# Attention operand staging regrouped by head group for fewer, larger loads, with the last tile of the first batch squared and split on the vector engine

A Trainium2 kernel in raw Bass, reviewed for correctness before it was run.

## The reference

~~~python
import numpy as np
import jax
import jax.numpy as jnp
def _softmax(x, axis=-1):
    return jax.nn.softmax(x, axis=axis)
def _gelu(x):
    return jax.nn.gelu(x, approximate=True)
def _silu(x):
    return jax.nn.silu(x)
def _sigmoid(x):
    return jax.nn.sigmoid(x)
def _layernorm(x, axis=-1, eps=1e-05):
    m = jnp.mean(x, axis=axis, keepdims=True)
    v = jnp.var(x, axis=axis, keepdims=True)
    return (x - m) / jnp.sqrt(v + eps)
def _scatter_add(tgt, idx, src, axis=0):
    return tgt.at[idx].add(src)
def _segment_sum(src, seg, n):
    return jax.ops.segment_sum(src, seg, n)
kernel_name = 'mk_macaron_d1_jaxref_r8_828cc2'
def setup_inputs(seed: int=0):
    np.random.seed(seed)
    _w = jnp.asarray
    def _L0_attn_setup():
        import jax, jax.numpy as jnp
        import numpy as np
        import math
        D_MODEL = 128
        N_HEADS = 16
        D_HEAD = D_MODEL // N_HEADS
        MAX_SEQ_LEN = 256
        BASE = 10000.0
        def _rope_tables(L):
            pos = jnp.arange(L, dtype=jnp.float32)[:, None]
            freqs = jnp.exp(-math.log(BASE) * jnp.arange(0, D_HEAD, 2, dtype=jnp.float32) / D_HEAD)
            angles = pos * freqs
            return (jnp.sin(angles), jnp.cos(angles))
        def _apply_rope(x, sin, cos):
            s = sin[None, :, None, :]
            c = cos[None, :, None, :]
            x_even, x_odd = (x[..., ::2], x[..., 1::2])
            rot_even = x_even * c - x_odd * s
            rot_odd = x_even * s + x_odd * c
            return jnp.stack([rot_even, rot_odd], axis=-1).reshape(x.shape)
        key = jax.random.key(seed)
        k0, k1, k2, k3, k4 = jax.random.split(key, 5)
        B, L = (2, 256)
        scale = 1.0 / math.sqrt(D_MODEL)
        return {'x': jax.random.normal(k0, (B, L, D_MODEL), dtype=jnp.float32), 'W_q': jax.random.normal(k1, (D_MODEL, D_MODEL), dtype=jnp.float32) * scale, 'W_k': jax.random.normal(k2, (D_MODEL, D_MODEL), dtype=jnp.float32) * scale, 'W_v': jax.random.normal(k3, (D_MODEL, D_MODEL), dtype=jnp.float32) * scale, 'W_o': jax.random.normal(k4, (D_MODEL, D_MODEL), dtype=jnp.float32) * scale}
    _L0_attn_in = _L0_attn_setup()
    def _L0_ffn_setup():
        import jax, jax.numpy as jnp
        import numpy as np
        BLOCK = 16
        _GRID = jnp.array([0.0, 0.5, 1.0, 1.5, 2.0, 3.0, 4.0, 6.0], dtype=jnp.float32)
        _MID = jnp.array([0.25, 0.75, 1.25, 1.75, 2.5, 3.5, 5.0], dtype=jnp.float32)
        def fp4_quant_dequant(x):
            shape = x.shape
            xb = x.reshape(shape[:-1] + (shape[-1] // BLOCK, BLOCK))
            scale = jnp.max(jnp.abs(xb), axis=-1, keepdims=True) / 6.0
            scale = jnp.maximum(scale, jnp.float32(1e-12))
            xn = xb / scale
            idx = jnp.searchsorted(_MID, jnp.abs(xn))
            q = _GRID[idx] * jnp.sign(xn) * scale
            return q.reshape(shape)
        def fp4_linear(x, w):
            xq = fp4_quant_dequant(x)
            wq = fp4_quant_dequant(w)
            return jnp.einsum('bsk,nk->bsn', xq, wq)
        key = jax.random.key(seed)
        k1, k2, k3, k4 = jax.random.split(key, 4)
        H, I = (128, 352)
        x = jax.random.normal(k1, (4, 512, H), dtype=jnp.float32)
        w_gate = jax.random.normal(k2, (I, H), dtype=jnp.float32) * 0.02
        w_up = jax.random.normal(k3, (I, H), dtype=jnp.float32) * 0.02
        w_down = jax.random.normal(k4, (H, I), dtype=jnp.float32) * 0.02
        return {'x': x, 'w_gate': w_gate, 'w_up': w_up, 'w_down': w_down}
    _L0_ffn_in = _L0_ffn_setup()
    _d = {'L0_attn_x': _L0_attn_in['x'], 'L0_attn_W_q': _L0_attn_in['W_q'], 'L0_attn_W_k': _L0_attn_in['W_k'], 'L0_attn_W_v': _L0_attn_in['W_v'], 'L0_attn_W_o': _L0_attn_in['W_o'], 'L0_ffn_w_gate': _L0_ffn_in['w_gate'], 'L0_ffn_w_up': _L0_ffn_in['w_up'], 'L0_ffn_w_down': _L0_ffn_in['w_down']}
    _x0 = _d['L0_attn_x']
    _d['L0_attn_x'] = jax.random.normal(jax.random.fold_in(jax.random.key(seed), 1), (2, 1024, 128), dtype=_x0.dtype)
    del _x0
    return _d
def reference(L0_attn_x, L0_attn_W_q, L0_attn_W_k, L0_attn_W_v, L0_attn_W_o, L0_ffn_w_gate, L0_ffn_w_up, L0_ffn_w_down):
    def _L0_attn_ref(x, W_q, W_k, W_v, W_o):
        import jax, jax.numpy as jnp
        import numpy as np
        import math
        D_MODEL = 128
        N_HEADS = 16
        D_HEAD = D_MODEL // N_HEADS
        MAX_SEQ_LEN = 256
        BASE = 10000.0
        def _rope_tables(L):
            pos = jnp.arange(L, dtype=jnp.float32)[:, None]
            freqs = jnp.exp(-math.log(BASE) * jnp.arange(0, D_HEAD, 2, dtype=jnp.float32) / D_HEAD)
            angles = pos * freqs
            return (jnp.sin(angles), jnp.cos(angles))
        def _apply_rope(x, sin, cos):
            s = sin[None, :, None, :]
            c = cos[None, :, None, :]
            x_even, x_odd = (x[..., ::2], x[..., 1::2])
            rot_even = x_even * c - x_odd * s
            rot_odd = x_even * s + x_odd * c
            return jnp.stack([rot_even, rot_odd], axis=-1).reshape(x.shape)
        B, L, _ = x.shape
        sin, cos = _rope_tables(L)
        q = (x @ W_q.T).reshape(B, L, N_HEADS, D_HEAD)
        k = (x @ W_k.T).reshape(B, L, N_HEADS, D_HEAD)
        v = (x @ W_v.T).reshape(B, L, N_HEADS, D_HEAD)
        q = _apply_rope(q, sin, cos)
        k = _apply_rope(k, sin, cos)
        scores = jnp.einsum('blhd,bshd->bhls', q, k) / math.sqrt(D_HEAD)
        weights = jax.nn.softmax(scores, axis=-1)
        out = jnp.einsum('bhls,bshd->blhd', weights, v).reshape(B, L, D_MODEL)
        return out @ W_o.T
    def _L0_ffn_ref(x, w_gate, w_up, w_down):
        import jax, jax.numpy as jnp
        import numpy as np
        BLOCK = 16
        _GRID = jnp.array([0.0, 0.5, 1.0, 1.5, 2.0, 3.0, 4.0, 6.0], dtype=jnp.float32)
        _MID = jnp.array([0.25, 0.75, 1.25, 1.75, 2.5, 3.5, 5.0], dtype=jnp.float32)
        def fp4_quant_dequant(x):
            shape = x.shape
            xb = x.reshape(shape[:-1] + (shape[-1] // BLOCK, BLOCK))
            scale = jnp.max(jnp.abs(xb), axis=-1, keepdims=True) / 6.0
            scale = jnp.maximum(scale, jnp.float32(1e-12))
            xn = xb / scale
            idx = jnp.searchsorted(_MID, jnp.abs(xn))
            q = _GRID[idx] * jnp.sign(xn) * scale
            return q.reshape(shape)
        def fp4_linear(x, w):
            xq = fp4_quant_dequant(x)
            wq = fp4_quant_dequant(w)
            return jnp.einsum('bsk,nk->bsn', xq, wq)
        gate = fp4_linear(x, w_gate)
        y = fp4_linear(x, w_up)
        h = jax.nn.silu(gate) * y
        return fp4_linear(h, w_down)
    x = L0_attn_x
    x = x + 0.5 * _L0_ffn_ref(_layernorm(x, axis=-1), L0_ffn_w_gate, L0_ffn_w_up, L0_ffn_w_down)
    x = x + _L0_attn_ref(_layernorm(x, axis=-1), L0_attn_W_q, L0_attn_W_k, L0_attn_W_v, L0_attn_W_o)
    x = x + 0.5 * _L0_ffn_ref(_layernorm(x, axis=-1), L0_ffn_w_gate, L0_ffn_w_up, L0_ffn_w_down)
    return x
_drawn_inputs = setup_inputs
def setup_inputs(seed=0):
    import zlib
    import numpy as np
    out = dict(_drawn_inputs(seed))
    spreads = {}
    factors = {'L0_ffn_w_gate': 5.542, 'L0_ffn_w_up': 5.279, 'L0_ffn_w_down': 5.291}
    for name, (base, spread) in spreads.items():
        noise = np.random.default_rng([zlib.crc32(name.encode()), seed]).standard_normal(out[name].shape)
        drawn = base * np.exp(spread * noise) if base else spread * noise
        out[name] = jnp.asarray(drawn.astype(out[name].dtype))
    for name, factor in factors.items():
        out[name] = (out[name] * factor).astype(out[name].dtype)
    return out
~~~

## The kernel before

This version passed the check below.

Parts that the change does not touch are left out, as marked.

~~~python
from contextlib import ExitStack
import numpy as np
import concourse.bass as bass
from concourse import mybir
ALU = mybir.AluOpType
ACT = mybir.ActivationFunctionType
AX = mybir.AxisListType
F32 = mybir.dt.float32
BF16 = mybir.dt.bfloat16
U32 = mybir.dt.uint32
I32 = mybir.dt.int32
P = 128
B, L, D = 2, 1024, 128
NT = L // P
H, DH = 16, 8
F = 352
QB = 16
G = 4
NG = H // G
FP = 88
FJ = 2 * F // FP
FK = [128, 128, F - 256]
QT = 4
QC = QT * P
SLOTS = 2
NS = 2
KR = 9 * DH
HR = 3 * DH
RT = H * HR // P
KS = KR + 3
VG = G * DH
VB = NG * NT * VG
EPS = 1e-5
SM_SCALE = 1.0 / float(np.sqrt(DH))
NORM_LIMIT = 28.0 * 2.0 / SM_SCALE
PRED = float(np.float32(1.0 - 2.0 ** -24))
EXP_BITS = 0x7F800000
HALF_BIT = 0x00400000
class Chain:
    def __init__(self, engine, sem):
        self.engine, self.sem, self.before, self.n = engine, sem, 0, 0
        engine.sem_clear(sem)
    def wait(self, lane=0):
        if self.n:
            self.engine.wait_ge(self.sem, self.before + lane + 1)
    def step(self, lanes, op):
        for k, lane in enumerate(lanes):
            self.wait(k)
            op(lane).then_inc(self.sem, 1)
        self.before, self.n = self.n, self.n + len(lanes)
def program(nc, x, wgu, wd, wqkv, wo, rope, ident, ident16, ones16, out):
    ctx = ExitStack()
    with ctx:
        def sb(name, shape, dt=F32):
            return ctx.enter_context(nc.sbuf_tensor(name, shape, dt))
        def sem(name):
            return ctx.enter_context(nc.semaphore(name))
        parts_dram = nc.dram_tensor("parts_dram", [2, B * H * HR, L], BF16, kind="Internal").ap()
        shift_dram = nc.dram_tensor("shift_dram", [3, B * H, L], BF16, kind="Internal").ap()
        X = sb("X", [P, (B * NT + 3) * D])
# ... lines 61 to 73 left out
        wscale = sb("wscale", [P, 2, 64])
        stats = sb("stats", [P, NS, 6])
        moments = sb("moments", [P, NS, 2])
        rstd = sb("rstd", [P, NS, 2])
        bscale = sb("bscale", [P, NS, 2, 32])
        xn = sb("xn", [P, NS, D])
        stats2 = sb("stats2", [P, NS, 6])
        moments2 = sb("moments2", [P, NS, 2])
        rstd2 = sb("rstd2", [P, NS, 2])
        xn2 = sb("xn2", [P, NS, D])
        magic_a = sb("magic_a", [P, NS, D])
        bscale_a = sb("bscale_a", [P, NS, 2, D // QB])
        magic = sb("magic", [P, NS, F])
        xT = sb("xT", [P, NS, D])
        xT2 = sb("xT2", [P, NS, D])
        th = sb("th", [P, NS, F])
        hq = sb("hq", [P, NS, F])
        hT = sb("hT", [P, NS, 3, D])
        qk_cos = sb("qk_cos", [P, NS, 2 * D])
        qk_sin = sb("qk_sin", [P, NS, 2 * D])
        rest = sb("rest", [P, NS, 2 * D])
        parts = sb("parts", [P, NS, 2 * H, 3, DH], BF16)
        shift16 = sb("shift16", [P, NS, H], BF16)
        partsT = sb("partsT", [P, B * NT, 2 * RT, P], BF16)
        shiftT = sb("shiftT", [H, B * NT, P], BF16)
        zeros16 = sb("zeros16", [B * H, L], BF16)
        norms = sb("norms", [P, B * NT, 2 * H])
        A_stage = sb("A_stage", [P, NS, D])
        V = sb("V", [P, B * VB])
        Kop = [sb(f"Kop{i}", [KS, G, L], BF16) for i in range(2)]
        Qop = [sb(f"Qop{i}", [KS, G, L], BF16) for i in range(2)]
        Vop = [sb(f"Vop{i}", [P, NT, G, 32]) for i in range(2)]
        prob = sb("prob", [P, 2, G, QC])
        Osb = sb("Osb", [P, 2, QC])
        rden = sb("rden", [P, 2, 4 * G])
        A = sb("A", [P, B * NT * D])
        norm_max = sb("norm_max", [P, B])
        norm_top = sb("norm_top", [1, B])
        by_maximum = sb("by_maximum", [1, B], I32)
        row_max = sb("row_max", [P, NT])
        row_max16 = sb("row_max16", [P, 3, NT], BF16)
        ps = [ctx.enter_context(nc.psum_tensor(f"ps{i}", [P, 2, 512], F32)) for i in range(4)]
        x_loaded, w_loaded, const_loaded = sem("x_loaded"), sem("w_loaded"), sem("const_loaded")
        w_chain, wq_ready, wT_psum, wT_copied = sem("w_chain"), sem("wq_ready"), sem("wT_psum"), sem("wT_copied")
        consts_set = sem("consts_set")
        a_chain, b_chain, c_chain, d_chain = sem("a_chain"), sem("b_chain"), sem("c_chain"), sem("d_chain")
        xn_ready = sem("xn_ready")
# ... lines 121 to 126 left out
        xn2_ready, xn2T_psum, xn2T_ready, qkv_ready = sem("xn2_ready"), sem("xn2T_psum"), sem("xn2T_ready"), sem("qkv_ready")
        qk_ready, v_copied, split_chain, parts_ready = sem("qk_ready"), sem("v_copied"), sem("split_chain"), sem("parts_ready")
        partsT_psum, partsT_ready, parts_stored = sem("partsT_psum"), sem("partsT_ready"), sem("parts_stored")
        ops_loaded, vop_ready = [sem("ops_loaded0"), sem("ops_loaded1")], sem("vop_ready")
        scores_ready, probs_ready, pv_done = sem("scores_ready"), sem("probs_ready"), sem("pv_done")
        o_copied, oT_psum, o_chain, attn_ready = sem("o_copied"), sem("oT_psum"), sem("o_chain"), sem("attn_ready")
        aT_psum, aT_ready, ao_ready = sem("aT_psum"), sem("aT_ready"), sem("ao_ready")
        out_stored = sem("out_stored")
        zeros_ready, rstd2_chain, staged = sem("zeros_ready"), sem("rstd2_chain"), sem("staged")
        squares_ready, norms_ready = sem("squares_ready"), sem("norms_ready")
        norm_max_ready, norm_maxT_psum, norm_top_ready = sem("norm_max_ready"), sem("norm_maxT_psum"), sem("norm_top_ready")
        choice_ready = sem("choice_ready")
        head_loaded = [sem(f"head_loaded{b}") for b in range(B)]
        head_scores = [sem(f"head_scores{b}") for b in range(B)]
        head_maxima = [sem(f"head_maxima{b}") for b in range(B)]
        head_split, head_stored = [sem(f"head_split{b}") for b in range(B)], [sem(f"head_stored{b}") for b in range(B)]
        head_chain = sem("head_chain")
        block = ctx.enter_context(nc.Block())
        def tile(at):
            return bass.ds(at * D, D)
        def copy_on(engine, out, in_):
            return engine.copy(out, in_) if engine is nc.scalar else engine.tensor_copy(out, in_)
        def quantise(v, chain, lanes, between=None):
            def blocks(t):
                return t.rearrange("p (b k) -> p b k", k=QB)
            def wide(a):
                return a.unsqueeze(2).to_broadcast([a.shape[0], a.shape[1], QB])
            chain.step(lanes, lambda a: v.tensor_reduce(a[2], blocks(a[0]), AX.X, ALU.max, apply_absolute_value=True))
            chain.step(lanes, lambda a: v.tensor_scalar(a[2], a[2], 1.0 / 6.0, a[6], ALU.mult, ALU.max))
            chain.step(lanes, lambda a: v.reciprocal(a[3], a[2]))
# ... lines 157 to 165 left out
            for k, a in enumerate(lanes):
                chain.wait(k)
                v.tensor_tensor(blocks(a[1]), blocks(a[4]), wide(a[2]), ALU.mult).then_inc(a[7], 1)
        def a_stats(v, at, s):
            c = Chain(v, a_chain)
# ... lines 171 to 180 left out
        def a_normalise(v, at, f, s):
            v.wait_ge(rstd_ready, f + 1)
            v.tensor_scalar(xn[:, s, :], X[:, tile(at)], moments[:, s, 0:1], rstd[:, s, 1:2],
                            ALU.subtract, ALU.mult).then_inc(xn_ready, 1)
        def a_quantise(v, at, f, s):
            c = Chain(v, a_chain)
            a_normalise(v, at, f, s)
            v.wait_ge(xn_ready, f + 1)
            quantise(v, c, [a_lane(s)])
        def pool_rstd(g, f, s, m, r, stats_ready, chain, ready):
            g.wait_ge(stats_ready, f + 1)
            g.tensor_tensor(r[:, s, 0:1], m[:, s, 1:2], eps[:, :], ALU.add).then_inc(chain, 1)
            g.wait_ge(chain, f + 1)
            g.tensor_tensor(r[:, s, 1:2], r[:, s, 0:1], minus_half[:, :], ALU.pow).then_inc(ready, 1)
        def a_transpose(pe, f, s, bank):
# ... lines 196 to 200 left out
        def a_gate(pe, f, s, bank):
            pe.wait_ge(xqT_ready, f + 1)
            pe.matmul(bank[:, 0:F], xT[:, s, :], wguT[:, 0:F], start=True, stop=True).then_inc(g_ready, 1)
        def a_up(pe, f, s, bank):
            pe.matmul(bank[:, 0:F], xT[:, s, :], wguT[:, F:2 * F], start=True, stop=True).then_inc(u_ready, 1)
        def b_tanh(a, f, s, bank):
            a.wait_ge(g_ready, f + 1)
            a.activation(th[:, s, :], bank[:, 0:F], ACT.Tanh, scale=0.5).then_inc(th_ready, 1)
        def b_products(v, c, f, s, banks):
# ... lines 210 to 213 left out
            c.wait()
            v.tensor_tensor(th[:, s, :], th[:, s, :], banks[:, 1, 0:F], ALU.mult).then_inc(gu_used, 1)
        def b_quantise(v, f, s, between=None):
            c = Chain(v, a_chain)
            v.wait_ge(gu_used, f + 1)
            quantise(v, c, [b_lane(s)], between)
        def b_hidden(v, f, s, banks):
            b_products(v, Chain(v, b_chain), f, s, banks)
            b_quantise(v, f, s)
        def ab_quantise(v, f, s, f2, s2, between=None):
            c = Chain(v, a_chain)
            v.wait_ge(gu_used, f + 1)
            v.wait_ge(xn_ready, f2 + 1)
            quantise(v, c, [b_lane(s), a_lane(s2)], between)
        def b_transpose(pe, f, s, bank):
            pe.wait_ge(hq_ready, f + 1)
            for k, kk in enumerate(FK):
                last = pe.transpose(bank[0:kk, k * P:(k + 1) * P], hq[:, s, k * P:k * P + kk], id32[:, :])
            last.then_inc(hT_psum, 1)
        def b_copy(e, f, s, bank):
            e.wait_ge(hT_psum, f + 1)
            copy_on(e, hT[:, s, 0:2, :], bank[:, 0:2 * P].rearrange("p (k n) -> p k n", k=2)).then_inc(hT_ready, 1)
            copy_on(e, hT[0:FK[2], s, 2, :], bank[0:FK[2], 2 * P:3 * P]).then_inc(hT_ready, 1)
        def b_down(pe, f, s, bank):
            pe.wait_ge(hT_ready, 2 * f + 2)
            for k, kk in enumerate(FK):
                last = pe.matmul(bank[:, 0:D], hT[0:kk, s, k, :], wdT[0:kk, k, :], start=(k == 0), stop=(k == 2))
            last.then_inc(y_ready, 1)
        def b_residual(v, at, f, bank):
            v.wait_ge(y_ready, f + 1)
# ... lines 244 to 251 left out
        def c_apply(v, at, f, s):
            v.wait_ge(rstd2_ready, f + 1)
            v.tensor_scalar(xn2[:, s, :], X[:, tile(at)], moments2[:, s, 0:1], rstd2[:, s, 1:2],
                            ALU.subtract, ALU.mult).then_inc(xn2_ready, 1)
        def c_transpose(pe, f, s, bank):
            pe.wait_ge(xn2_ready, f + 1)
# ... lines 258 to 261 left out
        def c_project(pe, f, s, bank):
            pe.wait_ge(xn2T_ready, f + 1)
            pe.matmul(bank[:, 0:3 * D], xT2[:, s, :], wqkv_sb[:, :], start=True, stop=True).then_inc(qkv_ready, 1)
        def d_rope(v, b, t, f, s, bank):
            c = Chain(v, d_chain)
# ... lines 267 to 270 left out
            def table(k, n):
                return rope_sb[:, bass.ds(t * 16 + k * half, n)].unsqueeze(1).to_broadcast([P, 2 * H, n])
            v.tensor_tensor(sin_part[:, :, 0, :], qk[:, :, 1, :], table(3, half), ALU.mult).then_inc(d_chain, 1)
            v.tensor_tensor(sin_part[:, :, 1, :], qk[:, :, 0, :], table(2, half), ALU.mult).then_inc(d_chain, 1)
            v.tensor_tensor(qk_cos[:, s, :].rearrange("p (h d) -> p h d", d=DH),
                            bank[:, 0:2 * D].rearrange("p (h d) -> p h d", d=DH), table(0, DH),
                            ALU.mult).then_inc(d_chain, 1)
            dst = V[:, bass.ds(b * VB, VB)].rearrange("p (g c) -> p g c", g=NG)[:, :, bass.ds(t * VG, VG)]
            v.tensor_copy(dst, bank[:, 2 * D:3 * D].rearrange("p (g c) -> p g c", g=NG)).then_inc(v_copied, 1)
            v.wait_ge(d_chain, 3)
            v.tensor_tensor(qk_cos[:, s, :], qk_cos[:, s, :], qk_sin[:, s, :], ALU.add).then_inc(qk_ready, 1)
        def d_norms(v, i, f, s):
            v.wait_ge(squares_ready, f + 1)
            v.tensor_reduce(norms[:, bass.ds(i, 1), :].rearrange("p a h -> p (a h)"),
                            qk_sin[:, s, :].rearrange("p (h d) -> p h d", d=DH), AX.X, ALU.add).then_inc(norms_ready, 1)
        def d_squares(g, f, s):
            g.wait_ge(qk_ready, f + 1)
            g.tensor_tensor(qk_sin[:, s, :], qk_cos[:, s, :], qk_cos[:, s, :], ALU.mult).then_inc(squares_ready, 1)
        def d_split(g, i, f, s, between=None):
            def part(k):
                return parts[:, s, :, k, :]
            def wide(t):
                return t[:, s, :].rearrange("p (h d) -> p h d", d=DH)
            c = Chain(g, split_chain)
            c.step([0], lambda _: g.tensor_copy(part(0), wide(qk_cos)))
            if between:
                between()
            c.step([0], lambda _: g.tensor_tensor(wide(rest), wide(qk_cos), part(0), ALU.subtract))
            c.step([0], lambda _: g.tensor_copy(part(1), wide(rest)))
            c.step([0], lambda _: g.tensor_tensor(wide(rest), wide(rest), part(1), ALU.subtract))
            c.wait()
            g.tensor_copy(part(2), wide(rest)).then_inc(parts_ready, 1)
            g.wait_ge(norms_ready, f + 1)
            g.tensor_tensor(shift16[:, s, :], norms[:, bass.ds(i, 1), 0:H].rearrange("p a h -> p (a h)"),
                            minus_half[:, 0:1].to_broadcast([P, H]), ALU.mult).then_inc(parts_ready, 1)
        def d_transpose(pe, f, s, bank):
            pe.wait_ge(parts_ready, 2 * f + 2)
            dst = bank.bitcast(BF16)
            rows = parts[:, s, :, :, :].rearrange("p h k d -> p (h k d)")
            for k in range(2 * RT):
                pe.transpose(dst[:, k * P:(k + 1) * P], rows[:, k * P:(k + 1) * P], id16[:, :])
            pe.transpose(dst[0:H, 2 * RT * P:(2 * RT + 1) * P], shift16[:, s, :], id16[:, :]).then_inc(partsT_psum, 1)
        def d_copy(a, i, f, bank):
            a.wait_ge(partsT_psum, f + 1)
            src = bank.bitcast(BF16)
            a.copy(partsT[:, bass.ds(i, 1), :, :].rearrange("p o k n -> p (o k) n"),
                   src[:, 0:2 * RT * P].rearrange("p (k n) -> p k n", n=P)).then_inc(partsT_ready, 1)
            a.copy(shiftT[:, bass.ds(i, 1), :].rearrange("p o n -> p (o n)"),
                   src[0:H, 2 * RT * P:(2 * RT + 1) * P]).then_inc(partsT_ready, 1)
        def d_store(sp, b, t, i):
            sp.wait_ge(partsT_ready, 2 * i + 2)
            cols = bass.ds(t * P, P)
            src = partsT[:, bass.ds(i, 1), :, :].rearrange("p o k n -> p (o k) n")
            for qk in range(2):
                dst = parts_dram[qk, bass.ds(b * (H * HR), H * HR), cols].rearrange("(k p) n -> p k n", p=P)
                sp.dma_start(dst, src[:, qk * RT:(qk + 1) * RT, :]).then_inc(parts_stored, 16)
            dst = shift_dram[0, bass.ds(b * H, H), cols]
            sp.dma_start(dst, shiftT[:, bass.ds(i, 1), :].rearrange("p o n -> p (o n)")).then_inc(parts_stored, 16)
        def w_stage(g, i, s):
            g.tensor_copy(A_stage[:, s, :], A[:, tile(i)]).then_inc(staged, 1)
        def w_transpose(pe, i, s, bank):
            pe.wait_ge(staged, i + 1)
            pe.transpose(bank[:, 0:P], A_stage[:, s, :], id32[:, :]).then_inc(aT_psum, 1)
        def w_copy(a, i, s, bank):
            a.wait_ge(aT_psum, i + 1)
            a.copy(xT2[:, s, :], bank[:, 0:P]).then_inc(aT_ready, 1)
        def w_project(pe, i, s, bank):
            pe.wait_ge(aT_ready, i + 1)
            pe.matmul(bank[:, 0:D], xT2[:, s, :], wo_sb[:, :], start=True, stop=True).then_inc(ao_ready, 1)
        def w_residual(v, at, i, s, bank):
            c = Chain(v, a_chain)
# ... lines 342 to 345 left out
            v.bn_aggr(moments[:, s, :], stats[:, s, :]).then_inc(moments_ready, 1)
        def over_tiles(engine, step, first, last):
            for t in range(first, 2):
                step(t, t % 2)
# ... lines 350 to 352 left out
        LAST_F = B * NT + NT + 2
        ATTN_FREE = 2
        UNITS = 2 * NG
        PER_LOOP = 4
        misc = ps[3]
        @block.sync
        def _(sp):
# ... lines 360 to 364 left out
            sp.dma_start(wd_sb[:, :], wd).then_inc(w_loaded, 16)
            sp.wait_ge(zeros_ready, 1)
            for k in range(1, 3):
                sp.dma_start(shift_dram[k], zeros16[:, :]).then_inc(parts_stored, 16)
            for par in range(2):
                sp.dma_start(Kop[par][KR:KS, :, :], ones16).then_inc(ops_loaded[par], 16)
            with sp.Fori(0, NT) as t:
                d_store(sp, 0, t, t)
            def load_group(n, par):
                def rows(qk, r0, count):
                    view = parts_dram[qk, bass.ds(n * (G * HR), G * HR), :]
                    return view.rearrange("(h r) n -> r h n", r=HR)[r0:r0 + count]
                for j in range(3):
                    sp.dma_start(Kop[par][j * HR:(j + 1) * HR, :, :], rows(1, 0, HR)).then_inc(ops_loaded[par], 16)
                    for i in range(3):
                        r0 = j * HR + i * DH
                        sp.dma_start(Qop[par][r0:r0 + DH, :, :], rows(0, j * DH, DH)).then_inc(ops_loaded[par], 16)
                sp.dma_start(Qop[par][KR:KS, :, :], shift_dram[:, bass.ds(n * G, G), :]).then_inc(ops_loaded[par], 16)
            def head_traffic(b, h):
                row = h * HR + b * (H * HR)
                sp.wait_ge(head_stored[b], h * 48 + 48)
                for j in range(3):
                    sp.dma_start(Kop[0][j * HR:(j + 1) * HR, 0, :],
                                 parts_dram[1, bass.ds(row, HR), :]).then_inc(head_loaded[b], 16)
                    for i in range(3):
                        r0 = j * HR + i * DH
                        sp.dma_start(Qop[0][r0:r0 + DH, 0, :],
                                     parts_dram[0, bass.ds(row + j * DH, DH), :]).then_inc(head_loaded[b], 16)
                sp.wait_ge(head_split[b], h + 1)
                for k in range(3):
                    dst = shift_dram[k, bass.ds(h + b * H, 1), :].rearrange("o (t p) -> p (o t)", p=P)
                    with nc.allow_non_contiguous_dma("the rare way"):
                        sp.dma_start(dst, row_max16[:, k, :]).then_inc(head_stored[b], 16)
            for b in range(B):
                sp.wait_ge(parts_stored, 32 + 48 * (b + 1) * NT)
                if b:
                    sp.wait_ge(ops_loaded[0], 16 + 16 * 13 * 3 * b)
                    sp.wait_ge(pv_done, SLOTS + (b * NG - 1) * 2 * NT)
                sp.wait_ge(choice_ready, b + 1)
                with sp.If(sp.value_load(by_maximum[0:1, b:b + 1]) > 0):
                    sp.sem_inc(head_stored[b], 48)
                    with sp.Fori(0, H) as h:
                        head_traffic(b, h)
                    sp.wait_ge(head_stored[b], 48 * (H + 1))
                for par in range(2):
                    if b:
                        sp.wait_ge(ops_loaded[par], 16 + 16 * 13 * 3 * b)
                        sp.wait_ge(pv_done, SLOTS + (b * NG - 1 + par) * 2 * NT)
                    load_group(b * NG + par, par)
                with sp.Fori(0, 2) as m:
                    for k in range(PER_LOOP):
                        if b == 0:
                            d_store(sp, 1, m * PER_LOOP + k, m * PER_LOOP + (NT + k))
                        if k % 2:
                            g0 = b * NG + k // 2
                            sp.wait_ge(pv_done, m * (4 * NT) + (SLOTS + (g0 + 1) * 2 * NT))
                            sp.wait_ge(ops_loaded[k // 2], m * (16 * 13) + (16 + 16 * 13 * (3 * b + 1)))
                            load_group(m * -2 + (g0 + 2), k // 2)
                if b == 1:
                    sp.wait_ge(x_updated, NT)
                    dst = out[0].rearrange("(p t) d -> p (t d)", t=NT)
                    sp.dma_start(dst[:, 0:(NT - 1) * D], X[:, D:NT * D]).then_inc(out_stored, 16)
                    sp.wait_ge(x_updated, NT + 1)
                    sp.dma_start(dst[:, (NT - 1) * D:NT * D], X[:, NT * D:(NT + 1) * D]).then_inc(out_stored, 16)
            dst = out[1].rearrange("(p t) d -> p (t d)", t=NT)
            with sp.Fori(0, NT) as t:
                sp.wait_ge(x_updated, t + (NT + 2))
                sp.dma_start(dst[:, bass.ds(t * D, D)], X[:, tile(t + (NT + 1))]).then_inc(out_stored, 16)
            sp.wait_ge(out_stored, 16 * (NT + 2))
            for par in range(2):
                sp.wait_ge(ops_loaded[par], 16 + 16 * 13 * 3 * B)
        @block.gpsimd
        def _(g):
            g.memset(zeros16[:, :], 0.0).then_inc(zeros_ready, 1)
            g.memset(minus_half[:, :], -0.5).then_inc(consts_set, 1)
            g.memset(eps[:, :], EPS).then_inc(consts_set, 1)
            g.memset(X[:, 0:D], 0.0).then_inc(consts_set, 1)
            g.memset(X[:, (B * NT + 1) * D:(B * NT + 3) * D], 0.0).then_inc(consts_set, 1)
            for par in range(2):
                g.memset(Vop[par][:, :, :, :], 1.0).then_inc(consts_set, 1)
            g.wait_ge(consts_set, 6)
            def rstd_1(f, s):
                pool_rstd(g, f, s, moments, rstd, moments_ready, rstd_chain, rstd_ready)
            def rstd_2(f, s):
                pool_rstd(g, f, s, moments2, rstd2, moments2_ready, rstd2_chain, rstd2_ready)
            for t in range(4):
                rstd_1(t, t % 2)
            rstd_2(0, 0)
            def tile_step(t, k, last=False):
                def between():
                    if not last:
                        rstd_1(t + 3, 1 - k)
                    rstd_2(t, k)
                d_squares(g, t - 1, 1 - k)
                d_split(g, t - 1, t - 1, 1 - k, between)
            over_tiles(g, tile_step, 1, NT - 2)
            tile_step(NT - 2, 0)
            for t in range(NT - 1, NT + 1):
                tile_step(t, t % 2, last=True)
            def group_v(n, par):
                g.wait_ge(pv_done, n * (2 * NT) + SLOTS)
                src = V[:, bass.ds(n * (NT * VG), NT * VG)].rearrange("p (t h d) -> p t h d", t=NT, h=G)
                g.tensor_copy(Vop[par][:, :, :, 0:DH], src).then_inc(vop_ready, 1)
            g.wait_ge(v_copied, NT)
            with g.Fori(0, 2) as m:
                for k in range(PER_LOOP):
                    if k % 2 == 0:
                        group_v(m * 2 + k // 2, k // 2)
                    U = m * PER_LOOP + k
                    d_squares(g, U + NT, k % 2)
                    rstd_1(U + (NT + 2), k % 2)
                    d_split(g, U + NT, U + NT, k % 2)
                    rstd_2(U + (NT + 1), (k + 1) % 2)
            g.wait_ge(v_copied, B * NT)
            g.wait_ge(attn_ready, ATTN_FREE + UNITS)
            with g.Fori(0, 2) as m:
                for k in range(PER_LOOP):
                    if k % 2 == 0:
                        group_v(m * 2 + (NG + k // 2), k // 2)
                    U = m * PER_LOOP + k
# ... lines 485 to 496 left out
        def _(v):
# ... lines 498 to 515 left out
            v.wait_ge(const_loaded, 16 * 5)
            def tile_step(t, k, first=False, last=False):
                ab_quantise(v, t, k, t + 2, k, between=None if first else lambda: c_apply(v, t, t - 1, 1 - k))
                if not first:
                    d_rope(v, 0, t - 1, t - 1, 1 - k, ps[2 + (1 - k)][:, 1, :])
                if not last:
                    a_stats(v, t + 4, 1 - k)
                b_products(v, Chain(v, b_chain), t + 1, 1 - k, ps[1 - k])
                c_normalise(v, t + 1, t, k, ps[k][:, 1, :])
                if not last:
                    a_normalise(v, t + 4, t + 3, 1 - k)
                if not first:
                    d_norms(v, t - 1, t - 1, 1 - k)
            tile_step(0, 0, first=True)
            over_tiles(v, tile_step, 1, NT - 2)
            tile_step(NT - 2, 0)
            tile_step(NT - 1, 1, last=True)
            b_quantise(v, NT, 0, between=lambda: c_apply(v, NT, NT - 1, 1))
            d_rope(v, 0, NT - 1, NT - 1, 1, ps[3][:, 1, :])
            d_norms(v, NT - 1, NT - 1, 1)
            c_normalise(v, NT + 1, NT, 0, ps[0][:, 1, :])
            def choose_shift(b):
                v.wait_ge(norms_ready, (b + 1) * NT)
                v.tensor_reduce(norm_max[:, b:b + 1], norms[:, b * NT:(b + 1) * NT, :], AX.XY,
                                ALU.max).then_inc(norm_max_ready, 1)
                v.wait_ge(norm_maxT_psum, b + 1)
                v.tensor_reduce(norm_top[:, b:b + 1], misc[0:1, 1, 0:P], AX.X, ALU.max).then_inc(norm_top_ready, 1)
                v.wait_ge(norm_top_ready, b + 1)
                v.tensor_scalar(by_maximum[:, b:b + 1], norm_top[:, b:b + 1], NORM_LIMIT, None,
                                ALU.is_gt).then_inc(choice_ready, 1)
                v.wait_ge(choice_ready, b + 1)
                with v.If(v.value_load(by_maximum[0:1, b:b + 1]) > 0):
                    with v.Fori(0, H) as h:
                        for t in range(NT):
                            v.wait_ge(head_scores[b], h * NT + (t + 1))
                            v.tensor_reduce(row_max[:, t:t + 1], ps[t % 2][:, :, :], AX.XY,
                                            ALU.max).then_inc(head_maxima[b], 1)
                        c = Chain(v, head_chain)
                        v.wait_ge(head_maxima[b], h * NT + NT)
                        c.step([0], lambda _: v.tensor_scalar(row_max[:, :], row_max[:, :], -1.0, None, ALU.mult))
                        for k in range(2):
                            c.step([0], lambda _: v.tensor_copy(row_max16[:, k, :], row_max[:, :]))
                            c.step([0], lambda _: v.tensor_tensor(row_max[:, :], row_max[:, :], row_max16[:, k, :],
                                                                  ALU.subtract))
                        c.wait()
                        v.tensor_copy(row_max16[:, 2, :], row_max[:, :]).then_inc(head_split[b], 1)
            choose_shift(0)
            def copy_o(u, qc):
                v.wait_ge(pv_done, u * NT + (SLOTS + NT))
                v.tensor_copy(Osb[:, qc, :], ps[2][:, qc, :]).then_inc(o_copied, 1)
            def divide(b, t0, grp, u, qc):
                v.wait_ge(oT_psum, u + 1)
                o = ps[2][:, qc, :].rearrange("p (t h c) -> p t h c", t=QT, h=G)
                rd = rden[:, qc, :].rearrange("p (t h o) -> p t h o", t=QT, o=1)
                v.reciprocal(rd, o[:, :, :, DH:DH + 1]).then_inc(o_chain, 1)
                v.wait_ge(o_chain, u + 1)
                dst = A[:, bass.ds(b * (NT * D) + qc * (QT * D), QT * D)].rearrange("p (t c) -> p t c", t=QT)
                dst = dst[:, :, bass.ds(grp * VG, VG)].rearrange("p t (h d) -> p t h d", h=G)
                v.tensor_tensor(dst, o[:, :, :, 0:DH], rd.to_broadcast([P, QT, G, DH]),
                                ALU.mult).then_inc(attn_ready, 1)
            with v.Fori(0, 2) as m:
                for k in range(PER_LOOP):
                    U = m * PER_LOOP + k
# ... lines 579 to 597 left out
            with v.Fori(0, 2) as m:
                for k in range(PER_LOOP):
                    U = m * PER_LOOP + k
# ... lines 601 to 640 left out
        def _(a):
# ... lines 642 to 653 left out
            b_tanh(a, 0, 0, ps[0][:, 0, :])
            def tile_step(t, k, first=0):
                a_copy(a, t + 1, 1 - k, ps[1 - k][:, 0, :])
                if first < 2:
# ... lines 658 to 677 left out
            with a.Fori(0, 2) as m:
                for k in range(PER_LOOP):
                    U = m * PER_LOOP + k
# ... lines 681 to 687 left out
            with a.Fori(0, 2) as m:
                for k in range(PER_LOOP):
                    U = m * PER_LOOP + k
# ... lines 691 to 719 left out
        def _(pe):
            pe.wait_ge(const_loaded, 16 * 5)
            pe.wait_ge(wq_ready, 1)
            for j in range(FJ):
                last = pe.transpose(ps[0][:, j // 4, (j % 4) * FP:(j % 4 + 1) * FP], wgu_sb[:, j * D:(j + 1) * D],
                                    id32[0:FP, 0:FP])
            last.then_inc(wT_psum, 1)
            pe.wait_ge(wq_ready, 2)
            for k, kk in enumerate(FK):
                last = pe.transpose(ps[1][0:kk, 0, k * P:(k + 1) * P], wd_sb[:, k * P:k * P + kk], id32[:, :])
            last.then_inc(wT_psum, 1)
            pe.wait_ge(wT_copied, 4)
            a_transpose(pe, 0, 0, ps[0][:, 0, :])
            a_gate(pe, 0, 0, ps[0][:, 0, :])
            a_up(pe, 0, 0, ps[0][:, 1, :])
            def tile_step(t, k, first=0):
                ab, ab1, cd, cd1 = ps[k], ps[1 - k], ps[2 + k], ps[2 + (1 - k)]
                a_transpose(pe, t + 1, 1 - k, ab1[:, 0, :])
# ... lines 738 to 749 left out
                b_down(pe, t, k, ab[:, 1, :])
            tile_step(0, 0, first=2)
            tile_step(1, 1, first=1)
            over_tiles(pe, tile_step, 2, NT)
            c_transpose(pe, NT - 1, 1, ps[3][:, 0, :])
            c_project(pe, NT - 1, 1, ps[3][:, 1, :])
# ... lines 756 to 760 left out
            pe.wait_ge(v_copied, NT)
            def choose_shift(b):
                pe.wait_ge(norm_max_ready, b + 1)
                pe.transpose(misc[0:1, 1, 0:P], norm_max[:, b:b + 1], id32[:, :]).then_inc(norm_maxT_psum, 1)
                pe.wait_ge(choice_ready, b + 1)
                with pe.If(pe.value_load(by_maximum[0:1, b:b + 1]) > 0):
                    with pe.Fori(0, H) as h:
                        pe.wait_ge(head_loaded[b], h * (16 * 12) + 16 * 12)
                        for t in range(NT):
                            if t >= 2:
                                pe.wait_ge(head_maxima[b], h * NT + (t - 1))
                            for q in range(2):
                                last = pe.matmul(ps[t % 2][:, q, :], Qop[0][0:KR, 0, t * P:(t + 1) * P],
                                                 Kop[0][0:KR, 0, q * QC:(q + 1) * QC], start=True, stop=True)
                            last.then_inc(head_scores[b], 1)
                    pe.wait_ge(head_maxima[b], H * NT)
            def scores(n0, k, st, pr):
                pe.wait_ge(probs_ready, n0 * (4 * NT) + (k * 2 * NT + 2 * st + pr + 1))
                for q in range(2):
                    j = 2 * pr + q
                    last = pe.matmul(ps[pr][:, q, :], Kop[k // 2][:, j, st * P:(st + 1) * P],
                                     Qop[k // 2][:, j, (k % 2) * QC:(k % 2 + 1) * QC], start=True, stop=True)
                last.then_inc(scores_ready, 1)
            def values(n0, k, st, pr):
                kk = (k % 2) * NT + st
# ... lines 786 to 790 left out
                for j in range(2 * pr, 2 * pr + 2):
                    last = pe.matmul(ps[2][32 * j:32 * j + 32, k % 2, :], Vop[k // 2][:, st, j, :],
                                     prob[:, kk % SLOTS, j, :], start=(st == 0), stop=(st == NT - 1))
                if pr:
                    last.then_inc(pv_done, 1)
            def turn(u, qc):
                pe.wait_ge(o_copied, u + 1)
                for k in range(QT):
                    last = pe.transpose(ps[2][:, qc, k * P:(k + 1) * P], Osb[:, qc, k * P:(k + 1) * P], id32[:, :])
                last.then_inc(oT_psum, 1)
            def attend(b, m, beside):
                n0 = m * 2 + b * NG
                for k in range(PER_LOOP):
                    if k % 2 == 0:
                        pe.wait_ge(ops_loaded[k // 2], m * (16 * 13) + (16 + 16 * 13 * (3 * b + 1)))
                    for st in range(NT):
                        for pr in range(2):
                            scores(n0, k, st, pr)
                            if st:
                                values(n0, k, st - 1, pr)
                            elif k:
# ... lines 812 to 821 left out
            pe.sem_inc(attn_ready, ATTN_FREE)
            with pe.Fori(0, 2) as m:
                def before(k, st):
                    c, sc = m * PER_LOOP + (k + NT), k % 2
# ... lines 826 to 906 left out
def kernel(L0_attn_x, L0_attn_W_q, L0_attn_W_k, L0_attn_W_v, L0_attn_W_o, L0_ffn_w_gate, L0_ffn_w_up, L0_ffn_w_down):
# ... lines 908 to 929 left out
    args = [nc.dram_tensor(k, a.shape, mybir.dt.from_np(a.dtype), kind="ExternalInput").ap() for k, a in arrays.items()]
    out = nc.dram_tensor("out", (B, L, D), F32, kind="ExternalOutput").ap()
# ... lines 932 to 935 left out
~~~

## The change

The bf16 parts of the rotated q and k are stored with the four heads of a group innermost, so one row index covers a contiguous run of four heads. A group then loads with five DMAs instead of thirteen, using a zero-step leading dimension to write the three copies. The rare row-maximum path works per group rather than per head. The last tile of batch 0 is squared and split on the vector engine instead of the slower gpsimd engine, which shortens the path to the first attention scores.

~~~diff
--- before.py
+++ after.py
@@ -26,8 +26,9 @@
 NS = 2
 KR = 9 * DH
 HR = 3 * DH
 RT = H * HR // P
+LOADS = 5
 KS = KR + 3
 VG = G * DH
 VB = NG * NT * VG
 EPS = 1e-5
@@ -91,9 +92,9 @@
         hT = sb("hT", [P, NS, 3, D])
         qk_cos = sb("qk_cos", [P, NS, 2 * D])
         qk_sin = sb("qk_sin", [P, NS, 2 * D])
         rest = sb("rest", [P, NS, 2 * D])
-        parts = sb("parts", [P, NS, 2 * H, 3, DH], BF16)
+        parts = sb("parts", [P, NS, 2 * NG, 3, DH, G], BF16)
         shift16 = sb("shift16", [P, NS, H], BF16)
         partsT = sb("partsT", [P, B * NT, 2 * RT, P], BF16)
         shiftT = sb("shiftT", [H, B * NT, P], BF16)
         zeros16 = sb("zeros16", [B * H, L], BF16)
@@ -109,10 +110,10 @@
         A = sb("A", [P, B * NT * D])
         norm_max = sb("norm_max", [P, B])
         norm_top = sb("norm_top", [1, B])
         by_maximum = sb("by_maximum", [1, B], I32)
-        row_max = sb("row_max", [P, NT])
-        row_max16 = sb("row_max16", [P, 3, NT], BF16)
+        row_max = sb("row_max", [P, G, NT])
+        row_max16 = sb("row_max16", [P, 3, G, NT], BF16)
         ps = [ctx.enter_context(nc.psum_tensor(f"ps{i}", [P, 2, 512], F32)) for i in range(4)]
         x_loaded, w_loaded, const_loaded = sem("x_loaded"), sem("w_loaded"), sem("const_loaded")
         w_chain, wq_ready, wT_psum, wT_copied = sem("w_chain"), sem("wq_ready"), sem("wT_psum"), sem("wT_copied")
         consts_set = sem("consts_set")
@@ -131,9 +132,9 @@
         scores_ready, probs_ready, pv_done = sem("scores_ready"), sem("probs_ready"), sem("pv_done")
         o_copied, oT_psum, o_chain, attn_ready = sem("o_copied"), sem("oT_psum"), sem("o_chain"), sem("attn_ready")
         aT_psum, aT_ready, ao_ready = sem("aT_psum"), sem("aT_ready"), sem("ao_ready")
         out_stored = sem("out_stored")
-        zeros_ready, rstd2_chain, staged = sem("zeros_ready"), sem("rstd2_chain"), sem("staged")
+        zeros_ready, rstd2_chain, last_split_chain, staged = sem("zeros_ready"), sem("rstd2_chain"), sem("last_split_chain"), sem("staged")
         squares_ready, norms_ready = sem("squares_ready"), sem("norms_ready")
         norm_max_ready, norm_maxT_psum, norm_top_ready = sem("norm_max_ready"), sem("norm_maxT_psum"), sem("norm_top_ready")
         choice_ready = sem("choice_ready")
         head_loaded = [sem(f"head_loaded{b}") for b in range(B)]
@@ -285,14 +286,14 @@
                             qk_sin[:, s, :].rearrange("p (h d) -> p h d", d=DH), AX.X, ALU.add).then_inc(norms_ready, 1)
         def d_squares(g, f, s):
             g.wait_ge(qk_ready, f + 1)
             g.tensor_tensor(qk_sin[:, s, :], qk_cos[:, s, :], qk_cos[:, s, :], ALU.mult).then_inc(squares_ready, 1)
-        def d_split(g, i, f, s, between=None):
+        def d_split(g, i, f, s, between=None, chain=None):
             def part(k):
-                return parts[:, s, :, k, :]
+                return parts[:, s, :, k, :, :].rearrange("p g d h -> p g h d")
             def wide(t):
-                return t[:, s, :].rearrange("p (h d) -> p h d", d=DH)
-            c = Chain(g, split_chain)
+                return t[:, s, :].rearrange("p (g h d) -> p g h d", h=G, d=DH)
+            c = Chain(g, chain or split_chain)
             c.step([0], lambda _: g.tensor_copy(part(0), wide(qk_cos)))
             if between:
                 between()
             c.step([0], lambda _: g.tensor_tensor(wide(rest), wide(qk_cos), part(0), ALU.subtract))
@@ -305,9 +306,9 @@
                             minus_half[:, 0:1].to_broadcast([P, H]), ALU.mult).then_inc(parts_ready, 1)
         def d_transpose(pe, f, s, bank):
             pe.wait_ge(parts_ready, 2 * f + 2)
             dst = bank.bitcast(BF16)
-            rows = parts[:, s, :, :, :].rearrange("p h k d -> p (h k d)")
+            rows = parts[:, s, :, :, :, :].rearrange("p g k d h -> p (g k d h)")
             for k in range(2 * RT):
                 pe.transpose(dst[:, k * P:(k + 1) * P], rows[:, k * P:(k + 1) * P], id16[:, :])
             pe.transpose(dst[0:H, 2 * RT * P:(2 * RT + 1) * P], shift16[:, s, :], id16[:, :]).then_inc(partsT_psum, 1)
         def d_copy(a, i, f, bank):
@@ -369,47 +370,42 @@
             for par in range(2):
                 sp.dma_start(Kop[par][KR:KS, :, :], ones16).then_inc(ops_loaded[par], 16)
             with sp.Fori(0, NT) as t:
                 d_store(sp, 0, t, t)
-            def load_group(n, par):
+            def load_parts(n, par, sem):
                 def rows(qk, r0, count):
                     view = parts_dram[qk, bass.ds(n * (G * HR), G * HR), :]
-                    return view.rearrange("(h r) n -> r h n", r=HR)[r0:r0 + count]
+                    view = view.rearrange("(r h) n -> r (h n)", h=G)[r0:r0 + count]
+                    return view.unsqueeze(0).to_broadcast([3, count, G * L])
+                sp.dma_start(Kop[par][0:KR, :, :].rearrange("r h n -> r (h n)"), rows(1, 0, HR)).then_inc(sem, 16)
                 for j in range(3):
-                    sp.dma_start(Kop[par][j * HR:(j + 1) * HR, :, :], rows(1, 0, HR)).then_inc(ops_loaded[par], 16)
-                    for i in range(3):
-                        r0 = j * HR + i * DH
-                        sp.dma_start(Qop[par][r0:r0 + DH, :, :], rows(0, j * DH, DH)).then_inc(ops_loaded[par], 16)
+                    dst = Qop[par][j * HR:(j + 1) * HR, :, :].rearrange("r h n -> r (h n)")
+                    sp.dma_start(dst, rows(0, j * DH, DH)).then_inc(sem, 16)
+            def load_group(n, par):
+                load_parts(n, par, ops_loaded[par])
                 sp.dma_start(Qop[par][KR:KS, :, :], shift_dram[:, bass.ds(n * G, G), :]).then_inc(ops_loaded[par], 16)
-            def head_traffic(b, h):
-                row = h * HR + b * (H * HR)
-                sp.wait_ge(head_stored[b], h * 48 + 48)
-                for j in range(3):
-                    sp.dma_start(Kop[0][j * HR:(j + 1) * HR, 0, :],
-                                 parts_dram[1, bass.ds(row, HR), :]).then_inc(head_loaded[b], 16)
-                    for i in range(3):
-                        r0 = j * HR + i * DH
-                        sp.dma_start(Qop[0][r0:r0 + DH, 0, :],
-                                     parts_dram[0, bass.ds(row + j * DH, DH), :]).then_inc(head_loaded[b], 16)
-                sp.wait_ge(head_split[b], h + 1)
+            def head_traffic(b, g):
+                sp.wait_ge(head_stored[b], g * 48 + 48)
+                load_parts(g + b * NG, 0, head_loaded[b])
+                sp.wait_ge(head_split[b], g + 1)
                 for k in range(3):
-                    dst = shift_dram[k, bass.ds(h + b * H, 1), :].rearrange("o (t p) -> p (o t)", p=P)
+                    dst = shift_dram[k, bass.ds(g * G + b * H, G), :].rearrange("h (t p) -> p h t", p=P)
                     with nc.allow_non_contiguous_dma("the rare way"):
-                        sp.dma_start(dst, row_max16[:, k, :]).then_inc(head_stored[b], 16)
+                        sp.dma_start(dst, row_max16[:, k, :, :]).then_inc(head_stored[b], 16)
             for b in range(B):
                 sp.wait_ge(parts_stored, 32 + 48 * (b + 1) * NT)
                 if b:
-                    sp.wait_ge(ops_loaded[0], 16 + 16 * 13 * 3 * b)
+                    sp.wait_ge(ops_loaded[0], 16 + 16 * LOADS * 3 * b)
                     sp.wait_ge(pv_done, SLOTS + (b * NG - 1) * 2 * NT)
                 sp.wait_ge(choice_ready, b + 1)
                 with sp.If(sp.value_load(by_maximum[0:1, b:b + 1]) > 0):
                     sp.sem_inc(head_stored[b], 48)
-                    with sp.Fori(0, H) as h:
-                        head_traffic(b, h)
-                    sp.wait_ge(head_stored[b], 48 * (H + 1))
+                    with sp.Fori(0, NG) as g:
+                        head_traffic(b, g)
+                    sp.wait_ge(head_stored[b], 48 * (NG + 1))
                 for par in range(2):
                     if b:
-                        sp.wait_ge(ops_loaded[par], 16 + 16 * 13 * 3 * b)
+                        sp.wait_ge(ops_loaded[par], 16 + 16 * LOADS * 3 * b)
                         sp.wait_ge(pv_done, SLOTS + (b * NG - 1 + par) * 2 * NT)
                     load_group(b * NG + par, par)
                 with sp.Fori(0, 2) as m:
                     for k in range(PER_LOOP):
@@ -417,9 +413,9 @@
                             d_store(sp, 1, m * PER_LOOP + k, m * PER_LOOP + (NT + k))
                         if k % 2:
                             g0 = b * NG + k // 2
                             sp.wait_ge(pv_done, m * (4 * NT) + (SLOTS + (g0 + 1) * 2 * NT))
-                            sp.wait_ge(ops_loaded[k // 2], m * (16 * 13) + (16 + 16 * 13 * (3 * b + 1)))
+                            sp.wait_ge(ops_loaded[k // 2], m * (16 * LOADS) + (16 + 16 * LOADS * (3 * b + 1)))
                             load_group(m * -2 + (g0 + 2), k // 2)
                 if b == 1:
                     sp.wait_ge(x_updated, NT)
                     dst = out[0].rearrange("(p t) d -> p (t d)", t=NT)
@@ -431,9 +427,9 @@
                 sp.wait_ge(x_updated, t + (NT + 2))
                 sp.dma_start(dst[:, bass.ds(t * D, D)], X[:, tile(t + (NT + 1))]).then_inc(out_stored, 16)
             sp.wait_ge(out_stored, 16 * (NT + 2))
             for par in range(2):
-                sp.wait_ge(ops_loaded[par], 16 + 16 * 13 * 3 * B)
+                sp.wait_ge(ops_loaded[par], 16 + 16 * LOADS * 3 * B)
         @block.gpsimd
         def _(g):
             g.memset(zeros16[:, :], 0.0).then_inc(zeros_ready, 1)
             g.memset(minus_half[:, :], -0.5).then_inc(consts_set, 1)
@@ -458,10 +454,10 @@
                 d_squares(g, t - 1, 1 - k)
                 d_split(g, t - 1, t - 1, 1 - k, between)
             over_tiles(g, tile_step, 1, NT - 2)
             tile_step(NT - 2, 0)
-            for t in range(NT - 1, NT + 1):
-                tile_step(t, t % 2, last=True)
+            tile_step(NT - 1, 1, last=True)
+            rstd_2(NT, 0)
             def group_v(n, par):
                 g.wait_ge(pv_done, n * (2 * NT) + SLOTS)
                 src = V[:, bass.ds(n * (NT * VG), NT * VG)].rearrange("p (t h d) -> p t h d", t=NT, h=G)
                 g.tensor_copy(Vop[par][:, :, :, 0:DH], src).then_inc(vop_ready, 1)
@@ -531,9 +527,11 @@
             tile_step(NT - 2, 0)
             tile_step(NT - 1, 1, last=True)
             b_quantise(v, NT, 0, between=lambda: c_apply(v, NT, NT - 1, 1))
             d_rope(v, 0, NT - 1, NT - 1, 1, ps[3][:, 1, :])
+            d_squares(v, NT - 1, 1)
             d_norms(v, NT - 1, NT - 1, 1)
+            d_split(v, NT - 1, NT - 1, 1, chain=last_split_chain)
             c_normalise(v, NT + 1, NT, 0, ps[0][:, 1, :])
             def choose_shift(b):
                 v.wait_ge(norms_ready, (b + 1) * NT)
                 v.tensor_reduce(norm_max[:, b:b + 1], norms[:, b * NT:(b + 1) * NT, :], AX.XY,
@@ -544,22 +542,22 @@
                 v.tensor_scalar(by_maximum[:, b:b + 1], norm_top[:, b:b + 1], NORM_LIMIT, None,
                                 ALU.is_gt).then_inc(choice_ready, 1)
                 v.wait_ge(choice_ready, b + 1)
                 with v.If(v.value_load(by_maximum[0:1, b:b + 1]) > 0):
-                    with v.Fori(0, H) as h:
-                        for t in range(NT):
-                            v.wait_ge(head_scores[b], h * NT + (t + 1))
-                            v.tensor_reduce(row_max[:, t:t + 1], ps[t % 2][:, :, :], AX.XY,
+                    with v.Fori(0, NG) as g:
+                        for n in range(G * NT):
+                            v.wait_ge(head_scores[b], g * (G * NT) + (n + 1))
+                            v.tensor_reduce(row_max[:, n // NT, n % NT:n % NT + 1], ps[n % 2][:, :, :], AX.XY,
                                             ALU.max).then_inc(head_maxima[b], 1)
                         c = Chain(v, head_chain)
-                        v.wait_ge(head_maxima[b], h * NT + NT)
-                        c.step([0], lambda _: v.tensor_scalar(row_max[:, :], row_max[:, :], -1.0, None, ALU.mult))
+                        v.wait_ge(head_maxima[b], g * (G * NT) + G * NT)
+                        c.step([0], lambda _: v.tensor_scalar(row_max[:, :, :], row_max[:, :, :], -1.0, None, ALU.mult))
                         for k in range(2):
-                            c.step([0], lambda _: v.tensor_copy(row_max16[:, k, :], row_max[:, :]))
-                            c.step([0], lambda _: v.tensor_tensor(row_max[:, :], row_max[:, :], row_max16[:, k, :],
-                                                                  ALU.subtract))
+                            c.step([0], lambda _: v.tensor_copy(row_max16[:, k, :, :], row_max[:, :, :]))
+                            c.step([0], lambda _: v.tensor_tensor(row_max[:, :, :], row_max[:, :, :],
+                                                                  row_max16[:, k, :, :], ALU.subtract))
                         c.wait()
-                        v.tensor_copy(row_max16[:, 2, :], row_max[:, :]).then_inc(head_split[b], 1)
+                        v.tensor_copy(row_max16[:, 2, :, :], row_max[:, :, :]).then_inc(head_split[b], 1)
             choose_shift(0)
             def copy_o(u, qc):
                 v.wait_ge(pv_done, u * NT + (SLOTS + NT))
                 v.tensor_copy(Osb[:, qc, :], ps[2][:, qc, :]).then_inc(o_copied, 1)
@@ -763,16 +761,17 @@
                 pe.wait_ge(norm_max_ready, b + 1)
                 pe.transpose(misc[0:1, 1, 0:P], norm_max[:, b:b + 1], id32[:, :]).then_inc(norm_maxT_psum, 1)
                 pe.wait_ge(choice_ready, b + 1)
                 with pe.If(pe.value_load(by_maximum[0:1, b:b + 1]) > 0):
-                    with pe.Fori(0, H) as h:
-                        pe.wait_ge(head_loaded[b], h * (16 * 12) + 16 * 12)
-                        for t in range(NT):
-                            if t >= 2:
-                                pe.wait_ge(head_maxima[b], h * NT + (t - 1))
+                    with pe.Fori(0, NG) as g:
+                        pe.wait_ge(head_loaded[b], g * (16 * 4) + 16 * 4)
+                        for n in range(G * NT):
+                            if n >= 2:
+                                pe.wait_ge(head_maxima[b], g * (G * NT) + (n - 1))
+                            q0 = n % NT * P
                             for q in range(2):
-                                last = pe.matmul(ps[t % 2][:, q, :], Qop[0][0:KR, 0, t * P:(t + 1) * P],
-                                                 Kop[0][0:KR, 0, q * QC:(q + 1) * QC], start=True, stop=True)
+                                last = pe.matmul(ps[n % 2][:, q, :], Qop[0][0:KR, n // NT, q0:q0 + P],
+                                                 Kop[0][0:KR, n // NT, q * QC:(q + 1) * QC], start=True, stop=True)
                             last.then_inc(head_scores[b], 1)
                     pe.wait_ge(head_maxima[b], H * NT)
             def scores(n0, k, st, pr):
                 pe.wait_ge(probs_ready, n0 * (4 * NT) + (k * 2 * NT + 2 * st + pr + 1))
@@ -801,9 +800,9 @@
             def attend(b, m, beside):
                 n0 = m * 2 + b * NG
                 for k in range(PER_LOOP):
                     if k % 2 == 0:
-                        pe.wait_ge(ops_loaded[k // 2], m * (16 * 13) + (16 + 16 * 13 * (3 * b + 1)))
+                        pe.wait_ge(ops_loaded[k // 2], m * (16 * LOADS) + (16 + 16 * LOADS * (3 * b + 1)))
                     for st in range(NT):
                         for pr in range(2):
                             scores(n0, k, st, pr)
                             if st:
~~~

## The check

The check is the build for the chip, then a run in the instruction-level simulator with its race detector on. The run must end, and the outputs must be finite and agree with the reference within bounds. The ways it can end:

A. it passes
B. a data race: two accesses to the same memory (SBUF, PSUM or DRAM) that nothing orders, a PSUM bank conflict among them
C. a semaphore race: a wait that different increments can meet, or an increment or clear that is not ordered with a wait and can change what the wait sees
D. deadlock or hang: instructions wait on each other for ever, whether the build finds the cycle, the simulator stops, or the run times out
E. NaN or inf turns up in an output or on the way
F. wrong values: finite, but they differ from the reference by more than the check allows
G. a read of memory that was never written or still holds another tile's data, or an access out of bounds
H. the build refuses the kernel: no space, an operand or instruction that the hardware rules do not allow, or a check of the builder such as low-precision accumulation
I. the chip stops the program with an error

## The review, before the run

**Layout.** `parts` flattens to g·96 + (k·8+d)·4 + h. Eight groups give 768 = 6·128 rows, so q fills transposes 0–2 and k fills 3–5, as `d_store` expects. `"(r h) n -> r (h n)"` with h=4 recovers r = k·8+d. K rows j·24+r receive all three parts, and Q rows j·24+i·8+d receive part j, as before. `wide` has shape [P,8,4,8] and matches `part(k)` with three free dimensions. Safe.

**DMA shapes.** The destination is [72, 4096] and the source is [3, 24, 4096]. Element counts agree, and partitions stay in dim 0 of the SBUF side. A builder that demands equal shapes would refuse it. The three-long outer dimension costs engines, but the semaphore still gains 16.

**Load counts.** `load_parts` issues 1+3 DMAs and the shift adds one, which is `LOADS = 5`. All `ops_loaded` waits use that constant. `head_loaded` rises 64 per group against `g * (16 * 4) + 16 * 4`. Safe.

**Rare path.** There are 32 maxima per group, and 4·32 = `H * NT`. `head_stored` ends at 48·5 = `48 * (NG + 1)`. PSUM reuse is held by `g * (G * NT) + (n - 1)`. Safe.

**Chain semaphore.** `Chain` clears its semaphore, so `last_split_chain` keeps the vector engine from clearing gpsimd's `split_chain`. Safe.

**squares_ready.** Gpsimd makes increments 1–7 and the vector engine makes the eighth. The vector engine has already waited for 7 in `d_norms(v, t - 1, ...)` at t=7, so the order is fixed. Gpsimd's ninth follows `qk_ready` 9. Safe.

**Slot 1 buffers (`rest`, `parts`, `shift16`).** Tile 7 overwrites what tile 5 left. PE's transpose of tile 5 waits for `parts_ready` 12. It appears to precede `c_project(pe, NT - 1, ...)`, whose `qkv_ready` gates the vector engine's `d_rope`. The use of `cd` and `first=2`/`first=1` imply a lag of two tiles. Safe on that reading.

**parts_ready.** This deserves the least trust. Gpsimd used to make every increment in one order, two per tile. Now gpsimd makes 1–14 for tiles 0–6, and the vector engine adds two for tile 7. PE waits `parts_ready, 2 * f + 2`, which is 14 for tile 6 and 16 for tile 7. The wait for 14 is sound only if the vector engine cannot increment before gpsimd's 13th and 14th.

The vector engine's last link to gpsimd before its split is `rstd2_ready` 8 in `c_apply(v, NT, NT - 1, 1)`. Gpsimd releases it from `between()` inside `d_split` of tile 6, after the first step only. Still ahead on gpsimd are two subtractions, the part-1 copy, the part-2 copy (first increment) and the shift (second increment).

From there the vector engine waits only on `qkv_ready` 8, its own `qk_ready`, `squares_ready` and `norms_ready`, and its own chains `a_chain`, `d_chain` and `last_split_chain`. PE issues `c_project` of tile 7 directly after its loop, before the transpose of tile 6, so PE adds no order either. The four hidden lines of `d_rope` must define `half`, `qk` and `sin_part`, which leaves room for little more than the `qkv_ready` wait.

The value 14 can therefore be 12 from gpsimd plus 2 from the vector engine. PE could then transpose slot 0 of `parts` and `shift16` before gpsimd has finished them. Timing probably favours gpsimd, with about four remaining ops against a dozen, so values would likely come out right. No semaphore enforces that order, however, and a race detector should report the ambiguous wait. A vector wait for `parts_ready` 14 before its own increments, or a separate semaphore, would close it.

**Deadlock.** The vector split needs nothing later on PE. `rstd_2(NT, 0)` on gpsimd still precedes its loop, after `c_normalise` of tile NT. None found.

**Numerics.** The same subtractions and bf16 roundings run, on another engine.

Chances: A 0.15, B 0.06, C 0.65, D 0.02, E 0.01, F 0.02, G 0.01, H 0.07, I 0.01.
Forecast: C

## The result

The version failed with a semaphore race.

~~~text
SemaphoreRace: DVE (I-1757) increments semaphore 137:parts_ready from 14 to 15 and is not ordered after PE (I-4700)'s wait for it >= 14, which can be met by Pool (I-800) (incremented it to 13), Pool (I-802) (incremented it to 14) and also by Pool (I-800) (incremented it to 13) and this update: on hardware the wait may pass after either.
~~~

## The repair

A later version passed the same check. Against the failing version:

~~~diff
--- before.py
+++ after.py
@@ -524,18 +524,19 @@
                     d_norms(v, t - 1, t - 1, 1 - k)
             tile_step(0, 0, first=True)
             over_tiles(v, tile_step, 1, NT - 2)
             tile_step(NT - 2, 0)
             tile_step(NT - 1, 1, last=True)
             b_quantise(v, NT, 0, between=lambda: c_apply(v, NT, NT - 1, 1))
             d_rope(v, 0, NT - 1, NT - 1, 1, ps[3][:, 1, :])
             d_squares(v, NT - 1, 1)
             d_norms(v, NT - 1, NT - 1, 1)
+            v.wait_ge(partsT_psum, NT - 1)
             d_split(v, NT - 1, NT - 1, 1, chain=last_split_chain)
             c_normalise(v, NT + 1, NT, 0, ps[0][:, 1, :])
             def choose_shift(b):
                 v.wait_ge(norms_ready, (b + 1) * NT)
                 v.tensor_reduce(norm_max[:, b:b + 1], norms[:, b * NT:(b + 1) * NT, :], AX.XY,
                                 ALU.max).then_inc(norm_max_ready, 1)
                 v.wait_ge(norm_maxT_psum, b + 1)
                 v.tensor_reduce(norm_top[:, b:b + 1], misc[0:1, 1, 0:P], AX.X, ALU.max).then_inc(norm_top_ready, 1)
                 v.wait_ge(norm_top_ready, b + 1)
~~~

## Why

**Two producers on one counter.** `parts_ready` tells PE that a tile's `parts` and `shift16` are written. Each `d_split` raises it twice, once after `g.tensor_copy(part(2), wide(rest))` and once after the `shift16` operation. PE waits `pe.wait_ge(parts_ready, 2 * f + 2)`. That wait is exact while one engine makes every increment in tile order, as gpsimd did before the change.

The change moved the last tile of batch 0 to the vector engine with `d_split(v, NT - 1, NT - 1, 1, chain=last_split_chain)`. Gpsimd still splits tiles 0 to 6, since its last batch-0 step is `tile_step(NT - 1, 1, last=True)`, which splits tile 6. Gpsimd thus makes increments 1 to 14 and the vector engine adds two more. PE's wait for tile 6 is 2·6 + 2 = 14.

**The order of events.** The vector engine's last printed wait on gpsimd is in `c_apply(v, NT, NT - 1, 1)`, which waits for `rstd2_ready` 8. Gpsimd gives that in `between()`, after only the first step of the tile 6 split. Still to come on gpsimd are the two subtractions, the copy to `part(1)`, the copy to `part(2)` and the shift.

The vector engine's remaining printed waits before its first increment of `parts_ready` are completed by its own increments. The hidden lines of `d_rope` may wait on PE, but the message shows that they give no sufficient order.

The message spells out the arithmetic. The wait for 14 can be met by Pool's 13 and Pool's 14, which are the `part(2)` copy and the shift of tile 6. It can also be met by Pool's 13 and the vector engine's first increment. In the second case PE can pass before gpsimd has finished writing tile 6's slot of `shift16`. In the simulated order the vector engine's update took the count from 14 to 15, so Pool did come first; the report is about the order that nothing enforces.

**The repair.** Its one added line is `v.wait_ge(partsT_psum, NT - 1)`, placed just before the vector engine's `d_split`. Each `d_transpose` raises `partsT_psum` once, on its final transpose. The seventh increment belongs to tile 6, and PE reaches it only after passing the wait for 14. The vector engine's increments of `parts_ready` now come after that wait, so only gpsimd can meet it.

This cures the fault and does not merely silence the report, because the alternative sum can no longer occur. The line also orders, directly, the reuse of slot 1 of `parts` and `shift16`. PE's transpose of tile 5 gives the sixth increment, so it has read that slot before tile 7 overwrites it.

The new layout of `parts`, `LOADS`, the zero-step loads, the rare path by groups and `last_split_chain` are unchanged in the version that passed. They have nothing to do with the fault.

**Not settled.** The message shows the mix of 13 and one vector increment. Whether 12 and two vector increments could occur is neither shown nor excluded by it; by the printed code nothing forbids it. It is also not shown whether the check would have objected to the reuse of slot 1 had this report not come first. A vector wait for `parts_ready` 14 before its own increments would also exclude the false sum, but it is not run. What the stall at the new wait costs in time is not shown.

## On a chip

The race is real on a chip, because the Trainium skill's "Trainium Architecture — The Big Picture" says that engines run in parallel and synchronise only through semaphores; if the vector engine got ahead, PE could transpose a slot of `shift16` still holding tile 4's values. By the code that shift is one constant per query and head, which division by the ones column of `Vop` should cancel unless the exponential leaves its range, so that mix might barely show in the output. If gpsimd lagged further, `part(1)` or `part(2)` would be stale too and the scores would be wrong; no chip run is shown.

## The review in hindsight

The review was right in letter and cause. The deciding step was to count who makes each increment: "gpsimd makes 1–14 for tiles 0–6, and the vector engine adds two for tile 7". It then looked for the vector engine's last link to gpsimd and found that `between()` releases it after the first step of the split. It also judged correctly that timing favours gpsimd, which the message's "from 14 to 15" bears out, and that favourable timing does not remove the fault.

One detail was incomplete. It wrote "The value 14 can therefore be 12 from gpsimd plus 2 from the vector engine", while the message names 13 from Pool plus one. The mix it missed needs gpsimd to be late by a single operation, the shift. The same list of remaining gpsimd operations would have shown it.

Its fix, a wait for `parts_ready` 14 or a separate semaphore, differs from the repair that ran. The repair waits on PE's own progress and so also covers the reuse of slot 1, which the review had closed only "on that reading" of lines left out.

## What to carry to other kernels

When work moves from one engine to another, list every semaphore that the moved helper increments, and check each threshold wait for sums that mix the two producers. A count does not prove a given event if increments that can arrive without that event can also add up to it; here nothing ordered the vector engine's increments after PE's wait for 14 or after gpsimd's fourteenth. The Trainium skill's "DMA: Bandwidth & Descriptors" describes the same trap for two DMAs in flight on one semaphore, where the later one's early completions fill the count. A simulated run in which the intended producer comes first does not close the question.
